# A change to a kernel

A Trainium2 kernel in raw Bass. Each change is traced through the code before it is run; then its result is given, and at the end why.

## The inputs

From the reference program:

~~~python
kernel_name = 'mk_early_fusion_embed_d1_tok_img512_r4_d51876'
~~~

The reference program's inputs, by name, type and shape:

~~~text
x: float32 [64, 96, 96, 3]
x_txt: int32 [64, 32]
L0_tok_conv_w: float32 [16, 16, 15, 128]
L0_tok_conv_b: float32 [128]
L0_tok_gamma: float32 [128]
L0_tok_beta: float32 [128]
L0_tok_dense_w: float32 [128, 128]
L0_tok_dense_b: float32 [128]
L0_txt_bin_embeddings: float32 [51, 128]
L0_txt_w1: float32 [1, 128]
L0_txt_b1: float32 [128]
L0_txt_w2: float32 [128, 128]
L0_txt_b2: float32 [128]
L0_attn_expand: float32 [128, 544]
L0_attn_project: float32 [256, 128]
L0_attn_position_bias_mult: float32 []
L0_ffn_gamma: float32 [128]
L0_ffn_beta: float32 [128]
L0_ffn_Wd: float32 [64, 128, 128]
L0_ffn_spline_bases: float32 [64, 128, 16]
L0_ffn_spline_slopes: float32 [64, 128, 16]
L0_ffn_Wu: float32 [64, 128, 128]
L0_ffn_scale: float32 [64]
~~~

## The kernel

This version passes the check below. Parts that the changes do not touch are left out, as marked.

~~~python
from contextlib import ExitStack
import numpy as np
import concourse.bass as bass
from concourse import mybir
F32 = mybir.dt.float32
BF16 = mybir.dt.bfloat16
I32 = mybir.dt.int32
ALU = mybir.AluOpType
ACT = mybir.ActivationFunctionType
AX = mybir.AxisListType
P = 128
D = 128
B = 64
IMG = 96
PATCH = 16
CH = 3
GRID_W = IMG // PATCH
S_IMG = GRID_W * GRID_W
S_TXT = 32
S = S_IMG + S_TXT
N = B * S
GB = 4
NG = B // GB
GI = GB * S_IMG
HI = GI // 2
GT = GB * S_TXT
GS = GB * S
WIN = PATCH + 2
KCH = 8
KP = (WIN * WIN - 4) * CH // KCH
BINS = 51
NB = BINS - 1
QK = 16
KOFF = 32
E = 64
CL = 8
TPC = E // CL
GRID = 16
T = N // P
TT = 2 * P
NT2 = N // TT
ST = 32
NTILE = -(-(E + (N - E) // ST) // 8) * 8
TI = 8
SI = TI * ST
NI = NTILE // TI
SLOTS = NTILE * ST
WROW = 2 * D + 2 * GRID
SIG_C = E // NG
EPS_TOK = 1e-3
EPS = 1e-5
HUGE = 3.0e38
RING = 4
WR = 4
ROW = 2 * D + 2
TOK, SCL = 2 * D, 2 * D + 1
def fixed(g):
    return isinstance(g, int)
def pipelined(eng, n, stages, unroll=2):
    stages = sorted(stages, key=lambda at: -at[0])
    depth = stages[0][0]
    head = -(-(depth + unroll) // unroll) * unroll
    rest = (n - head) // unroll * unroll + head
    def peeled(i):
        for lag, stage in stages:
            if 0 <= i - lag < n:
                stage(i - lag, (i - lag) % unroll)
    for i in range(head):
        peeled(i)
    with eng.Fori(head // unroll, rest // unroll) as turn:
        for u in range(unroll):
            for lag, stage in stages:
                stage(turn * unroll + (u - lag), (u - lag) % unroll)
    for i in range(rest, n + depth):
        peeled(i)
def free_again(eng, sem, g, slots):
    if not fixed(g) or g >= slots:
        eng.wait_ge(sem, g - slots + 1)
def spread_to(ap, dim, count):
    ap = ap.unsqueeze(dim)
    return ap.broadcast_to([count if i == dim else n for i, n in enumerate(ap.shape)])
def build(nc, t, out):
    with ExitStack() as ctx:
        def sb(name, shape, dt=F32):
            return ctx.enter_context(nc.sbuf_tensor(name, shape, dt))
        def sem(name):
            return ctx.enter_context(nc.semaphore(name))
        bank = [ctx.enter_context(nc.psum_tensor(f"bank{i}", [P, 512], F32)) for i in range(8)]
        slots = nc.dram_tensor("slots", (SLOTS, ROW), F32).ap()
        ident = sb("ident", [P, P])
        centre = sb("centre", [P, P])
        c128 = sb("c128", [P, 2])
        before = sb("before", [P, P], BF16)
        upto = sb("upto", [E, E], BF16)
        ones_bf = sb("ones_bf", [P, P], BF16)
        tie = sb("tie", [P, E])
        tile_no = sb("tile_no", [E, NTILE])
        rel = sb("rel", [S, S])
        causal = sb("causal", [S, S])
# ... lines 100 to 106 left out
        bins = sb("bins", [BINS, D])
        x_col = sb("x_col", [GT, NG], I32)
        is0 = sb("is0", [GT, NG])
        not0 = sb("not0", [GT, NG])
# ... lines 111 to 120 left out
        h2T = sb("h2T", [P, N])
        x_txt = h2T[:, 0:B * S_TXT].bitcast(I32)
        ctr1 = h2T
        ctr2 = nxT
# ... lines 125 to 132 left out
        LOOK = 2 * GRID // 2 * SI
# ... lines 134 to 145 left out
        keys = sb("keys", [P, 2, 2 * E])
        best = sb("best", [P, 2, 2])
        small = sb("small", [P, 2, 8])
        sig_sum = sb("sig_sum", [P, E])
        sig_tile = sb("sig_tile", [P, E])
        sig_clsum = sb("sig_clsum", [P, CL])
        sig_cl = sb("sig_cl", [P, CL])
        w_tile = sb("w_tile", [P, E], BF16)
        w_cl = sb("w_cl", [P, E], BF16)
        cnt = sb("cnt", [P, E], BF16)
        tot_i = sb("tot_i", [E, 2], I32)
        ntile = sb("ntile", [E, 2], BF16)
        ends = sb("ends", [E, 1])
        started = sb("started", [E, NTILE], BF16)
        owner = sb("owner", [P, NTILE], I32)
        base = sb("base", [P, E])
        slot_f = sb("slot_f", [P, T])
        slot_i = sb("slot_i", [P, T], I32)
        token_no = sb("token_no", [P, T], I32)
        scaled = sb("scaled", [P, 2, 2 * E])
        wts = sb("wts", [P, WR, TI, WROW])
        rows_in = sb("rows_in", [P, WR, 2, ROW])
        blank = rows_in[:, :, :, :].rearrange("p r a c -> p (r a) c")
        rows_out = sb("rows_out", [P, 2, 2, D])
        bits = h2T[:, 0:4 * SI].bitcast(I32).rearrange("p (b n) -> p b n", n=SI)
        plus1 = h2T[:, 4 * SI:5 * SI]
        cell_at = h2T[:, 5 * SI:6 * SI]
        below = h2T[:, 6 * SI:7 * SI]
        inside = h2T[:, 7 * SI:8 * SI]
        s_ld = {k: sem(f"ld_{k}") for k in ("const", "text", "image", "attn", "route")}
        s_patch = [sem(f"patch{i}") for i in range(RING)]
        names = """conv_used fold_done fold_step setup_step mask_ready
            hid_ready enc_mm enc_ready sim_mm top_ready exp_ready prob_step prob_ready pt_mm pt_ready
            emb_mm emb_ready txt_cols
            conv_mm conv_ready ctr_mm ctr_ready var_mm root_ready recip_ready spread_mm norm_ready
            dense_mm img_ready bias_mm bias_ready
            ctr1_mm ctr1_ready var1_mm root1_ready recip1_ready spread1_mm x1_ready nx1_ready hx_ready
            pre_mm gate_ready
            qk_mm q_ready k_ready lin_mm loc_ready vT_ready vt_mm v_ready s_mm soft_step sum_step shifted_ready
            expd_ready p_ready pp_mm pp_ready av_mm at_ready out_mm h2_ready
            ctr2_mm ctr2_ready var2_mm root2_ready recip2_ready spread2_mm x2_ready res_ready xf_ready sign_ready
            turn_mm xf_out res_out score_mm key_step choice_ready
            sig_used sig_red sig_step sig_ready
            cnt_ready scan_ready place_step route_mm route_dve owner_ready slots_ready zero_set zero_filled scattered scale_step
            turn3_mm x3_ready h3_mm cell_ready fill_ready wait_carried look_step spline_ready y_mm y_ready
            row_ready row_waited scale_ready numbered blank_set""".split()
        s = {name: sem(name) for name in names}
        s_sig = [sem(f"sig{i}") for i in range(WR)]
        s_rows = [sem(f"rows{i}") for i in range(WR)]
        s_wts = [sem(f"wts{i}") for i in range(WR)]
        s_stored = [sem(f"stored{i}") for i in range(WR)]
        COLS = dict(w1=0, b1=1, b2=2, conv_b=3, tok_gamma=4, tok_beta=5, dense_b=6, ffn_gamma=7, ffn_beta=8)
        def col(name):
            return cols[:, COLS[name]:COLS[name] + 1]
        def cols_of(g, width):
            return bass.ds(g * width, width)
        sig_buf = wts[:, :, 0:SIG_C, 0:D]
        block = ctx.enter_context(nc.Block())
        @block.sync
        def _(sp):
            sp.dma_start(x_txt[:, :], t["x_row"].partition_broadcast(P)).then_inc(s_ld["text"], 16)
            for name, dst in (("cols", cols), ("w2", w2), ("bins_t", bins_t), ("x_col", x_col), ("bins", bins)):
                sp.dma_start(dst[:, :], t[name]).then_inc(s_ld["text"], 16)
            sp.dma_start(ident[:, :], t["ident"]).then_inc(s_ld["const"], 16)
            sp.dma_start(centre[:, :], t["centre"]).then_inc(s_ld["const"], 16)
            sp.dma_start(c128[:, :], t["c128"]).then_inc(s_ld["const"], 16)
            sp.dma_start(eps[:, :], t["eps"]).then_inc(s_ld["const"], 16)
            sp.dma_start(w5, t["w5"]).then_inc(s_ld["image"], 16)
            sp.dma_start(dense[:, :], t["dense"]).then_inc(s_ld["image"], 16)
            def load_sig(c):
                if c >= WR:
                    sp.wait_ge(s["sig_red"], c - WR + 1)
                sp.dma_start(sig_buf[:, c % WR],
                             t["packs"][c * SIG_C:(c + 1) * SIG_C, :, 0:D].rearrange("e p h -> p e h")
                             ).then_inc(s_sig[c % WR], 16)
            for c in range(WR):
                load_sig(c)
            for g in range(NG):
                if g == RING:
                    for c in range(WR, NG):
                        load_sig(c)
                if g >= RING:
                    sp.wait_ge(s["conv_mm"], g - RING + 1)
                sp.dma_start(patches[:, g % RING], t["patches"][g]).then_inc(s_patch[g % RING], 16)
            sp.wait_ge(s["owner_ready"], 1)
            sp.wait_ge(s["sig_red"], NG)
            def load_packs(g, par):
                free_again(sp, s["y_mm"], g, WR)
                for j in range(TI):
                    e = sp.value_load(owner[0:1, bass.ds(g * TI + j, 1)], min_val=0, max_val=E - 1)
                    sp.dma_start(wts[:, par, j, :], t["packs"][bass.ds(e, 1)].rearrange("e p w -> (e p) w")
                                 ).then_inc(s_wts[par], 16)
            def load_rows(g, par):
                if fixed(g) and g == 0:
                    sp.wait_ge(s["scattered"], 16 * T)
                if not fixed(g) or g >= WR:
                    sp.wait_ge(s_stored[par], (g - par) * (32 // WR))
                sp.dma_start(rows_in[:, par],
                             slots[bass.ds(g * SI, SI), :].rearrange("(a p) c -> p a c", p=P)
                             ).then_inc(s_rows[par], 16)
            pipelined(sp, NI, [(0, load_packs), (1, load_rows)], unroll=WR)
            for k in range(WR):
                sp.wait_ge(s_stored[k], 32 * len(range(k, NI, WR)))
        @block.gpsimd
        def _(pool):
            for name, dst in (("before", before), ("upto", upto), ("ones_bf", ones_bf), ("tie", tie),
                              ("tile_no", tile_no), ("token_no", token_no)):
                pool.dma_start(dst[:, :], t[name]).then_inc(s_ld["route"], 16)
            pool.dma_start(scale_row[:, :], t["scale"].partition_broadcast(P)).then_inc(s_ld["route"], 16)
            pool.wait_ge(s_ld["image"], 32)
            for k in range(1, 5):
                if k > 1:
                    pool.wait_ge(s["fold_step"], k - 1)
                pool.tensor_tensor(w5[:, 0, :], w5[:, 0, :], w5[:, k, :], ALU.add
                                   ).then_inc(s["fold_step"] if k < 4 else s["fold_done"], 1)
            def add_norm(g, par):
                pool.wait_ge(s["x1_ready"], g + 1)
                here = hT[:, cols_of(g, TT)]
                pool.tensor_tensor(here, here, s_d[:, par, 0:TT], ALU.add).then_inc(s["hx_ready"], 1)
            pipelined(pool, NT2, [(3, add_norm)])
            pool.memset(blank, 0.0).then_inc(s["zero_set"], 1)
            pool.wait_ge(s["zero_set"], 1)
            pool.memset(blank[:, :, TOK:TOK + 1].bitcast(I32), N).then_inc(s["blank_set"], 1)
            pool.wait_ge(s["blank_set"], 1)
            some = P * 2 * WR
            for c in range(0, SLOTS, some):
                n = min(some, SLOTS - c)
                pool.dma_start(slots[c:c + n, :].rearrange("(p a) c -> p a c", p=P),
                               blank[:, 0:n // P, :]).then_inc(s["zero_filled"], 16)
            n_zero = -(-SLOTS // some)
            def add_res(g, par):
                pool.wait_ge(s["x2_ready"], g + 1)
                free_again(pool, s["turn_mm"], g, 2)
                pool.tensor_tensor(s_e[:, par, 0:TT], h2T[:, cols_of(g, TT)], s_d[:, par, 0:TT],
                                   ALU.add).then_inc(s["res_ready"], 1)
            pipelined(pool, NT2, [(4, add_res)])
            pool.wait_ge(s["zero_filled"], 16 * n_zero)
            pool.wait_ge(s["slots_ready"], 1)
            pool.wait_ge(s["res_out"], NT2)
            pool.wait_ge(s["scale_ready"], NT2)
            pool.wait_ge(s["numbered"], 1)
            for i in range(T):
                pool.indirect_dma_start(slots[:, :], bass.IndirectOffsetOnAxis(ap=slot_i[:, i:i + 1], axis=0),
                                        rows[:, i, :], None).then_inc(s["scattered"], 16)
            def store(g, par):
                pool.wait_ge(s["y_ready"], 2 * g + 2)
                here = rows_out[:, par % 2]
                pool.tensor_tensor(here, here, rows_in[:, par, :, D:2 * D], ALU.add).then_inc(s["row_ready"], 1)
                pool.wait_ge(s["row_ready"], g + 1)
                pool.sem_inc(s["row_waited"], 1)
                for a in range(2):
                    pool.indirect_dma_start(
                        out[:, :], bass.IndirectOffsetOnAxis(ap=rows_in[:, par, a, TOK:TOK + 1].bitcast(I32), axis=0),
                        here[:, a, :], None, bounds_check=N - 1, oob_is_err=False).then_inc(s_stored[par], 16)
            pipelined(pool, NI, [(2, store)], unroll=WR)
        @block.scalar
        def _(act):
            for name, dst in (("rel", rel), ("causal", causal), ("veil", veil), ("expand", expand)):
                act.dma_start(dst[:, :], t[name]).then_inc(s_ld["attn"], 16)
            act.dma_start(project[:, :, :], t["project"]).then_inc(s_ld["attn"], 16)
            act.dma_start(pbm[:, :], t["pbm"].partition_broadcast(P)).then_inc(s_ld["attn"], 16)
            act.wait_ge(s_ld["text"], 16 * 6)
            def hidden(g, par):
                free_again(act, s["enc_mm"], g, 2)
                act.activation(s_a[:, par, 0:GT], x_txt[:, cols_of(g, GT)], ACT.Relu, bias=col("b1"),
                               scale=col("w1")).then_inc(s["hid_ready"], 1)
            def encoded(g, par):
                act.wait_ge(s["enc_mm"], g + 1)
                free_again(act, s["sim_mm"], g, 2)
                act.activation(s_b[:, par, 0:GT], bank[0][:, 0:GT], ACT.Identity, bias=col("b2")
                               ).then_inc(s["enc_ready"], 1)
            def exps(g, par):
                act.wait_ge(s["top_ready"], g + 1)
                free_again(act, s["prob_ready"], g, 2)
                act.activation(s_c[:, par, 0:NB], bank[4 + par][:, 0:NB], ACT.Exp, bias=small[:, par, 0:1],
                               accum_out=small[:, par, 1:2]).then_inc(s["exp_ready"], 1)
            def embedded(g, par):
                act.wait_ge(s["emb_mm"], g + 1)
                act.activation(hT[:, cols_of(g, GS)].rearrange("p (b s) -> p b s", s=S)[:, :, S_IMG:S],
                               bank[3][:, 0:GT].rearrange("p (b s) -> p b s", s=S_TXT), ACT.Copy
                               ).then_inc(s["emb_ready"], 1)
            pipelined(act, NG, [(0, hidden), (1, encoded), (3, exps), (5, embedded)])
            def conv_out(g, par):
                act.wait_ge(s["conv_mm"], g + 1)
                free_again(act, s["ctr_mm"], g, 2)
                act.activation(s_a[:, par, 0:GI], bank[0][:, 0:GI], ACT.Identity, bias=col("conv_b")
                               ).then_inc(s["conv_ready"], 1)
            def centred(g, par):
                act.wait_ge(s["ctr_mm"], g + 1)
                free_again(act, s["norm_ready"], g, 2)
                act.activation(s_b[:, par, 0:GI], bank[1][:, 0:GI], ACT.Copy).then_inc(s["ctr_ready"], 1)
                act.activation(s_c[:, par, 0:GI], bank[1][:, 0:GI], ACT.Square).then_inc(s["ctr_ready"], 1)
            def root(g, par):
                act.wait_ge(s["var_mm"], g + 1)
                free_again(act, s["recip_ready"], g, 2)
                act.activation(roots[0:HI, par, 0:2], bank[2][0:HI, 0:2], ACT.Sqrt, bias=eps[0:HI, 0:1]
                               ).then_inc(s["root_ready"], 1)
            def image_out(g, par):
                act.wait_ge(s["dense_mm"], g + 1)
                act.activation(hT[:, cols_of(g, GS)].rearrange("p (b s) -> p b s", s=S)[:, :, 0:S_IMG],
                               bank[4][:, 0:GI].rearrange("p (b s) -> p b s", s=S_IMG), ACT.Identity,
                               bias=dense_bias[:, 0:1]).then_inc(s["img_ready"], 1)
# ... lines 348 to 350 left out
            act.wait_ge(s_ld["const"], 16 * 4)
            pipelined(act, NG, [(0, conv_out), (1, centred), (2, root), (4, image_out)])
            def centred1(g, par):
                act.wait_ge(s["ctr1_mm"], g + 1)
                act.activation(ctr1[:, cols_of(g, TT)], bank[0][:, 0:TT], ACT.Copy).then_inc(s["ctr1_ready"], 1)
                free_again(act, s["var1_mm"], g, 2)
                act.activation(s_c[:, par, 0:TT], bank[0][:, 0:TT], ACT.Square).then_inc(s["ctr1_ready"], 1)
            def root1(g, par):
                act.wait_ge(s["var1_mm"], g + 1)
                free_again(act, s["recip1_ready"], g, 2)
                v = bank[1][:, 0:2]
                act.activation(roots[:, par, 0:2], v, ACT.Sqrt, bias=eps[:, 1:2]).then_inc(s["root1_ready"], 1)
                act.activation(roots[:, par, 2:4], v, ACT.Sqrt, bias=eps[:, 2:3], scale=1.0 + EPS
                               ).then_inc(s["root1_ready"], 1)
            pipelined(act, NT2, [(0, centred1), (1, root1)])
            def gates(g, par):
                act.wait_ge(s["pre_mm"], g + 1)
                act.activation(gate_loc[:, cols_of(g, GS)], bank[4 + par][:, 0:GS], ACT.Gelu
                               ).then_inc(s["gate_ready"], 1)
                act.activation(gate_v[:, cols_of(g, GS)], bank[6 + par][:, 0:GS], ACT.Gelu
                               ).then_inc(s["gate_ready"], 1)
            pipelined(act, NG, [(0, gates)])
            def q_out(g, par):
                act.wait_ge(s["qk_mm"], g + 1)
                free_again(act, s["s_mm"], g, 2)
                act.activation(s_a[0:QK, par], bank[0][0:QK, 0:GS], ACT.Copy).then_inc(s["q_ready"], 1)
            def v_out(g, par):
                act.wait_ge(s["vt_mm"], g + 1)
                free_again(act, s["av_mm"], g, 2)
                act.activation(s_v[0:S, par], bank[3][0:S, :], ACT.Copy).then_inc(s["v_ready"], 1)
            def soft_exp(g, par):
                act.wait_ge(s["shifted_ready"], g + 1)
                act.activation(s_d[0:S, par], s_d[0:S, par], ACT.Exp).then_inc(s["expd_ready"], 1)
            def p_out(g, par):
                act.wait_ge(s["pp_mm"], g + 1)
                free_again(act, s["av_mm"], g, 2)
                act.activation(s_c[0:S, par], bank[5][0:S, 0:GS], ACT.Copy).then_inc(s["pp_ready"], 1)
            def attended(g, par):
                act.wait_ge(s["av_mm"], g + 1)
                free_again(act, s["out_mm"], g, 2)
                act.activation(s_e[:, par], bank[6][:, 0:GS], ACT.Copy).then_inc(s["at_ready"], 1)
            pipelined(act, NG, [(0, q_out), (2, soft_exp), (3, v_out), (4, p_out), (5, attended)])
            def centred2(g, par):
                act.wait_ge(s["ctr2_mm"], g + 1)
                act.activation(ctr2[:, cols_of(g, TT)], bank[0][:, 0:TT], ACT.Copy).then_inc(s["ctr2_ready"], 1)
                free_again(act, s["var2_mm"], g, 2)
                act.activation(s_c[:, par, 0:TT], bank[0][:, 0:TT], ACT.Square).then_inc(s["ctr2_ready"], 1)
            def root2(g, par):
                act.wait_ge(s["var2_mm"], g + 1)
                free_again(act, s["recip2_ready"], g, 2)
                v = bank[1][:, 0:2]
                act.activation(roots[:, par, 0:2], v, ACT.Sqrt, bias=eps[:, 1:2]).then_inc(s["root2_ready"], 1)
                act.activation(roots[:, par, 2:4], v, ACT.Sqrt, bias=eps[:, 2:3], scale=1.0 + EPS
                               ).then_inc(s["root2_ready"], 1)
            def affine(g, par):
                act.wait_ge(s["x2_ready"], g + 1)
                free_again(act, s["turn_mm"], g, 2)
                act.activation(s_c2[:, par], s_xn[:, par], ACT.Identity, bias=col("ffn_beta"),
                               scale=col("ffn_gamma")).then_inc(s["xf_ready"], 1)
                act.wait_ge(s["xf_ready"], g + 1)
                act.activation(signs[:, par], s_c2[:, par], ACT.Sign).then_inc(s["sign_ready"], 1)
            def turned(g, par):
                act.wait_ge(s["turn_mm"], g + 1)
                pair = rows[:, bass.ds(g * 2, 2), :]
                act.activation(pair[:, :, 0:D], bank[4][:, 0:TT].rearrange("p (i d) -> p i d", d=D), ACT.Copy
                               ).then_inc(s["xf_out"], 1)
                act.activation(pair[:, :, D:2 * D], bank[5][:, 0:TT].rearrange("p (i d) -> p i d", d=D), ACT.Copy
                               ).then_inc(s["res_out"], 1)
            s_xn = s_v[:, :, 0:TT]
            s_c2 = s_a[:, :, 0:TT]
            pipelined(act, NT2, [(0, centred2), (1, root2), (4, affine), (6, turned)])
            def x_out(g, par):
                act.wait_ge(s["turn3_mm"], g + 1)
                free_again(act, s["h3_mm"], g, 2)
                act.activation(s_a[:, par % 2, 0:SI], bank[0][:, 0:SI], ACT.Copy).then_inc(s["x3_ready"], 1)
            def cell(g, par):
                act.wait_ge(s["h3_mm"], g + 1)
                free_again(act, s["spline_ready"], g, 2)
                act.activation(s_b[:, par % 2, 0:SI], bank[1][:, 0:SI], ACT.Sigmoid).then_inc(s["cell_ready"], 1)
            def fill(g, par):
                for a in range(2):
                    tab = wts[:, par, :, 2 * D + a * GRID:2 * D + (a + 1) * GRID:2]
                    act.activation(look[:, par % 2, a].rearrange("p k (j n) -> p k j n", n=ST),
                                   spread_to(tab.rearrange("p j k -> p k j"), 3, ST),
                                   ACT.Copy).then_inc(s["fill_ready"], 1)
            def y_out(g, par):
                act.wait_ge(s["y_mm"], g + 1)
                if not fixed(g) or g >= 2:
                    before_last = (par - 2) % WR
                    act.wait_ge(s_stored[before_last], (g - 2 - before_last) * (32 // WR) + 32)
                for a in range(2):
                    act.activation(rows_out[:, par % 2, a], bank[2][:, a * D:(a + 1) * D], ACT.Copy,
                                   scale=rows_in[:, par, a, SCL:SCL + 1]).then_inc(s["y_ready"], 1)
            pipelined(act, NI, [(0, x_out), (0, cell), (0, fill), (2, y_out)], unroll=WR)
        @block.tensor
        def _(pe):
            def mm(o, l, r, start=True, stop=True):
                return pe.matmul(o, l, r, start=start, stop=stop)
            pe.wait_ge(s_ld["text"], 16 * 6)
            pe.wait_ge(s_ld["const"], 16 * 4)
            def encode(g, par):
                pe.wait_ge(s["hid_ready"], g + 1)
                free_again(pe, s["enc_ready"], g, 1)
                mm(bank[0][:, 0:GT], w2[:, :], s_a[:, par, 0:GT]).then_inc(s["enc_mm"], 1)
            def similar(g, par):
                pe.wait_ge(s["enc_ready"], g + 1)
                free_again(pe, s["exp_ready"], g, 2)
                mm(bank[4 + par][:, 0:NB], s_b[:, par, 0:GT], bins_t[:, :]).then_inc(s["sim_mm"], 1)
            def turn_p(g, par):
                pe.wait_ge(s["prob_ready"], g + 1)
                free_again(pe, s["pt_ready"], g, 1)
                pe.transpose(bank[2][:, 0:GT], s_d[:, par, 0:P], ident[:, :]).then_inc(s["pt_mm"], 1)
            def embed(g, par):
                pe.wait_ge(s["pt_ready"], g + 1)
                free_again(pe, s["emb_ready"], g, 1)
                mm(bank[3][:, 0:GT], bins[:, :], s_e[0:BINS, par, 0:GT]).then_inc(s["emb_mm"], 1)
            pipelined(pe, NG, [(0, encode), (2, similar), (4, turn_p), (5, embed)])
            pe.wait_ge(s_ld["image"], 32)
            pe.wait_ge(s["emb_ready"], NG)
# ... lines 470 to 472 left out
            def conv(g, par):
                r = par % RING
                pe.wait_ge(s_patch[r], (g - par) * (16 // RING) + 16)
                free_again(pe, s["conv_ready"], g, 1)
                for k in range(KCH):
                    last = mm(bank[0][:, 0:GI], folded[:, k, :], patches[:, r, k, :], k == 0, k == KCH - 1)
                last.then_inc(s["conv_mm"], 1)
            def centre_y(g, par):
                pe.wait_ge(s["conv_ready"], g + 1)
                if not fixed(g) or g >= 1:
                    pe.wait_ge(s["ctr_ready"], 2 * g)
                mm(bank[1][:, 0:GI], centre[:, :], s_a[:, par % 2, 0:GI]).then_inc(s["ctr_mm"], 1)
            def variance(g, par):
                pe.wait_ge(s["ctr_ready"], 2 * g + 2)
                free_again(pe, s["root_ready"], g, 1)
                for j in range(2):
                    last = mm(bank[2][0:HI, j:j + 1], s_c[:, par % 2, j * HI:(j + 1) * HI], c128[:, 0:1])
                last.then_inc(s["var_mm"], 1)
            def spread(g, par):
                pe.wait_ge(s["recip_ready"], g + 1)
                free_again(pe, s["norm_ready"], g, 1)
                for j in range(2):
                    last = mm(bank[3][:, j * HI:(j + 1) * HI],
                              recips[0:HI, par % 2, j:j + 1].broadcast_to([HI, P]), ident[0:HI, 0:HI])
                last.then_inc(s["spread_mm"], 1)
            def dense_mm(g, par):
                pe.wait_ge(s["norm_ready"], g + 1)
                free_again(pe, s["img_ready"], g, 1)
                mm(bank[4][:, 0:GI], dense[:, :], s_d[:, par % 2, 0:GI]).then_inc(s["dense_mm"], 1)
            pipelined(pe, NG, [(0, conv), (1, centre_y), (2, variance), (3, spread), (4, dense_mm)], unroll=RING)
            pe.wait_ge(s["img_ready"], NG)
            def centre_h(g, par):
                if not fixed(g) or g >= 1:
                    pe.wait_ge(s["ctr1_ready"], 2 * g)
                mm(bank[0][:, 0:TT], centre[:, :], hT[:, cols_of(g, TT)]).then_inc(s["ctr1_mm"], 1)
            def variance1(g, par):
                pe.wait_ge(s["ctr1_ready"], 2 * g + 2)
                if not fixed(g) or g >= 1:
                    pe.wait_ge(s["root1_ready"], 2 * g)
                for j in range(2):
                    last = mm(bank[1][:, j:j + 1], s_c[:, par, j * P:(j + 1) * P], c128[:, 0:1])
                last.then_inc(s["var1_mm"], 1)
# ... lines 515 to 525 left out
            def gate_mm(g, par):
                if not fixed(g) or g >= 2:
                    pe.wait_ge(s["gate_ready"], 2 * g - 2)
                mm(bank[4 + par][:, 0:GS], expand[:, 2 * P:3 * P], nxT[:, cols_of(g, GS)])
                mm(bank[6 + par][:, 0:GS], expand[:, 3 * P:4 * P], nxT[:, cols_of(g, GS)]
                   ).then_inc(s["pre_mm"], 1)
# ... lines 532 to 555 left out
            def turn_probs(g, par):
                pe.wait_ge(s["p_ready"], g + 1)
                free_again(pe, s["pp_ready"], g, 1)
                for j in range(GB):
                    at = slice(j * S, (j + 1) * S)
                    last = pe.transpose(bank[5][0:S, at], s_g[0:S, par, at], ident[0:S, 0:S])
                last.then_inc(s["pp_mm"], 1)
# ... lines 563 to 570 left out
            def project_mm(g, par):
                pe.wait_ge(s["at_ready"], g + 1)
                free_again(pe, s["h2_ready"], g, 1)
                mm(bank[7][:, 0:GS], project[:, 0, :], gate_loc[:, cols_of(g, GS)], True, False)
                mm(bank[7][:, 0:GS], project[:, 1, :], s_e[:, par], False, True).then_inc(s["out_mm"], 1)
            pipelined(pe, NG, [(0, qk_lin), (2, values_scores), (4, turn_probs), (5, attend), (6, project_mm)])
            pe.wait_ge(s["h2_ready"], NG)
            pe.wait_ge(s["sig_ready"], 1)
            def centre_2(g, par):
                if not fixed(g) or g >= 1:
                    pe.wait_ge(s["ctr2_ready"], 2 * g)
                mm(bank[0][:, 0:TT], centre[:, :], h2T[:, cols_of(g, TT)]).then_inc(s["ctr2_mm"], 1)
            def variance2(g, par):
                pe.wait_ge(s["ctr2_ready"], 2 * g + 2)
                if not fixed(g) or g >= 1:
                    pe.wait_ge(s["root2_ready"], 2 * g)
                for j in range(2):
                    last = mm(bank[1][:, j:j + 1], s_c[:, par, j * P:(j + 1) * P], c128[:, 0:1])
                last.then_inc(s["var2_mm"], 1)
# ... lines 590 to 597 left out
            def turn_score(g, par):
# ... lines 599 to 601 left out
                free_again(pe, s["res_out"], g, 1)
                if not fixed(g) or g >= 1:
                    pe.wait_ge(s["key_step"], 2 * g - 1)
                for j in range(2):
                    at = slice(j * P, (j + 1) * P)
                    mm(bank[6][:, j * E:(j + 1) * E], signs[:, par, at], w_cl[:, :], True, False)
                    mm(bank[6][:, j * E:(j + 1) * E], signs[:, par, at], w_tile[:, :], False, True
                       ).then_inc(s["score_mm"], 1)
                for j in range(2):
                    at = slice(j * P, (j + 1) * P)
                    pe.transpose(bank[4][:, at], s_a[:, par, at], ident[:, :])
                    last = pe.transpose(bank[5][:, at], s_e[:, par, at], ident[:, :])
                last.then_inc(s["turn_mm"], 1)
            pipelined(pe, NT2, [(0, centre_2), (1, variance2), (3, spread2), (5, turn_score)])
            pe.wait_ge(s["cnt_ready"], 1)
            pe.wait_ge(s_ld["route"], 16 * 7)
            mm(bank[0][0:E, 0:1], cnt[:, :], ones_bf[:, 0:1]).then_inc(s["route_mm"], 1)
            pe.wait_ge(s["route_dve"], 3)
            mm(bank[1][:, 0:E], ntile[:, 1:2].broadcast_to([E, P]), before[0:E, 0:E], True, False)
            mm(bank[1][:, 0:E], before[:, :], cnt[:, :], False, True)
            mm(bank[2][0:E, 0:1], upto[:, :], ntile[:, 0:1]).then_inc(s["route_mm"], 1)
            pe.wait_ge(s["route_dve"], 5)
            mm(bank[3][:, 0:NTILE], ones_bf[0:E, :], started[:, :]).then_inc(s["route_mm"], 1)
            pe.wait_ge(s["res_out"], NT2)
            def turn_rows(g, par):
                pe.wait_ge(s_rows[par], (g - par) * (16 // WR) + 16)
                free_again(pe, s["x3_ready"], g, 1)
                for a in range(2):
                    last = pe.transpose(bank[0][:, a * P:(a + 1) * P], rows_in[:, par, a, 0:D], ident[:, :])
                last.then_inc(s["turn3_mm"], 1)
            def down(g, par):
                pe.wait_ge(s_wts[par], (g - par) * (16 * TI // WR) + 16 * TI)
                pe.wait_ge(s["x3_ready"], g + 1)
                free_again(pe, s["cell_ready"], g, 1)
                for j in range(TI):
                    at = slice(j * ST, (j + 1) * ST)
                    last = mm(bank[1][:, at], wts[:, par, j, 0:D], s_a[:, par % 2, at])
                last.then_inc(s["h3_mm"], 1)
            def up(g, par):
                pe.wait_ge(s["spline_ready"], g + 1)
                if not fixed(g) or g >= 1:
                    pe.wait_ge(s["y_ready"], 2 * g)
                for j in range(TI):
                    a, q = j // 4, j % 4
                    last = mm(bank[2][q * ST:(q + 1) * ST, a * D:(a + 1) * D],
                              s_c[:, par % 2, j * ST:(j + 1) * ST], wts[:, par, j, D:2 * D])
                last.then_inc(s["y_mm"], 1)
            pipelined(pe, NI, [(0, turn_rows), (0, down), (2, up)], unroll=WR)
        @block.vector
        def _(dve):
            dve.wait_ge(s_ld["text"], 16 * 6)
            dve.tensor_scalar(is0[:, :], x_col[:, :], 0.0, None, ALU.is_equal).then_inc(s["setup_step"], 1)
            dve.tensor_scalar(not0[:, :], x_col[:, :], 0.0, None, ALU.not_equal).then_inc(s["setup_step"], 1)
            dve.wait_ge(s["setup_step"], 2)
            dve.memset(s_d[:, :, BINS:P], 0.0).then_inc(s["setup_step"], 1)
            dve.wait_ge(s["setup_step"], 3)
            def top(g, par):
                dve.wait_ge(s["sim_mm"], g + 1)
                dve.tensor_reduce(small[:, par, 0:1], bank[4 + par][:, 0:NB], AX.X, ALU.max, negate=True
                                  ).then_inc(s["top_ready"], 1)
            def probs(g, par):
                dve.wait_ge(s["exp_ready"], g + 1)
                free_again(dve, s["pt_mm"], g, 2)
# ... lines 665 to 670 left out
            def p_out(g, par):
                dve.wait_ge(s["pt_mm"], g + 1)
                free_again(dve, s["emb_mm"], g, 2)
                dve.tensor_copy(s_e[0:BINS, par, 0:GT], bank[2][0:BINS, 0:GT]).then_inc(s["pt_ready"], 1)
            def sum_wd(g, par):
                dve.wait_ge(s_sig[par], (g - par) * (16 // WR) + 16)
                dve.tensor_reduce(sig_sum[:, bass.ds(g * SIG_C, SIG_C)], sig_buf[:, par], AX.X, ALU.add
                                  ).then_inc(s["sig_red"], 1)
            pipelined(dve, NG, [(2, lambda g, par: top(g, par % 2)), (3, lambda g, par: probs(g, par % 2)),
                                (4, lambda g, par: p_out(g, par % 2)), (4, sum_wd)], unroll=WR)
            dve.wait_ge(s["sig_red"], NG)
            def sign_of(dst, src, scratch):
                n = sign_of.n
                dve.tensor_scalar(scratch, src, 0.0, None, ALU.is_lt).then_inc(s["sig_step"], 1)
                dve.tensor_scalar(dst, src, 0.0, None, ALU.is_gt).then_inc(s["sig_step"], 1)
                dve.wait_ge(s["sig_step"], n + 2)
                dve.tensor_tensor(dst, dst, scratch, ALU.subtract).then_inc(s["sig_step"], 1)
                dve.wait_ge(s["sig_step"], n + 3)
                sign_of.n = n + 4
# ... lines 690 to 695 left out
            sign_of(sig_cl[:, :], sig_clsum[:, :], scr[:, 0:CL])
            dve.tensor_scalar(w_tile[:, :], sig_tile[:, :], float(TPC), None, ALU.mult).then_inc(s["sig_step"], 1)
            dve.tensor_scalar(w_cl[:, :].rearrange("p (c j) -> p c j", j=TPC),
                              spread_to(sig_cl[:, :], 2, TPC), CL * 4096.0, None, ALU.mult
                              ).then_inc(s["sig_ready"], 1)
            dve.wait_ge(s["sig_ready"], 1)
# ... lines 702 to 708 left out
            def recip(g, par):
                dve.wait_ge(s["root_ready"], g + 1)
                free_again(dve, s["spread_mm"], g, 2)
                dve.reciprocal(recips[0:HI, par, 0:2], roots[0:HI, par, 0:2]).then_inc(s["recip_ready"], 1)
            def norm(g, par):
                dve.wait_ge(s["spread_mm"], g + 1)
                dve.wait_ge(s["ctr_ready"], 2 * g + 2)
                free_again(dve, s["dense_mm"], g, 2)
                dve.scalar_tensor_tensor(out=s_d[:, par, 0:GI], in0=s_b[:, par, 0:GI], scalar=col("tok_gamma"),
                                         in1=bank[3][:, 0:GI], op0=ALU.mult, op1=ALU.mult
                                         ).then_inc(s["norm_ready"], 1)
            pipelined(dve, NG, [(2, recip), (3, norm)])
            def recip1(g, par):
                dve.wait_ge(s["root1_ready"], 2 * g + 2)
                free_again(dve, s["spread1_mm"], g, 2)
                dve.reciprocal(recips[:, par, 0:4], roots[:, par, 0:4]).then_inc(s["recip1_ready"], 1)
# ... lines 725 to 767 left out
            def add_out(g, par):
                dve.wait_ge(s["out_mm"], g + 1)
                dve.tensor_tensor(h2T[:, cols_of(g, GS)], hT[:, cols_of(g, GS)], bank[7][:, 0:GS], ALU.add
                                  ).then_inc(s["h2_ready"], 1)
            pipelined(dve, NG, [(0, kv), (2, shifted), (3, normalised), (6, add_out)])
            def recip2(g, par):
                dve.wait_ge(s["root2_ready"], 2 * g + 2)
                free_again(dve, s["spread2_mm"], g, 2)
                dve.reciprocal(recips[:, par, 0:4], roots[:, par, 0:4]).then_inc(s["recip2_ready"], 1)
# ... lines 777 to 784 left out
            def choose(g, par):
# ... lines 786 to 796 left out
                dve.tensor_tensor(mine, onehot[:, :, bass.ds(g * 2, 2)].rearrange("p e i -> p i e"),
                                  spread_to(scale_row[:, :], 1, 2), ALU.mult).then_inc(s["scale_step"], 1)
                dve.wait_ge(s["scale_step"], g + 1)
                dve.tensor_reduce(rows[:, bass.ds(g * 2, 2), SCL], mine, AX.X, ALU.add).then_inc(s["scale_ready"], 1)
            dve.wait_ge(s_ld["route"], 16 * 7)
            dve.tensor_copy(rows[:, :, TOK].bitcast(I32), token_no[:, :]).then_inc(s["numbered"], 1)
            pipelined(dve, NT2, [(1, recip2), (3, norm2), (6, choose)])
            dve.wait_ge(s["choice_ready"], NT2)
            with nc.allow_low_precision("counts up to T are exact in bfloat16"):
                dve.tensor_reduce(cnt[:, :], onehot, AX.X, ALU.add).then_inc(s["cnt_ready"], 1)
            flat = hT[:, 0:E * T]
            dve.tensor_tensor_scan(upto_here, flat, flat, 0.0, ALU.add, ALU.max).then_inc(s["scan_ready"], 1)
            dve.wait_ge(s["route_mm"], 1)
            dve.tensor_scalar(tot_i[:, 0:1], bank[0][0:E, 0:1], float(ST - 1), None, ALU.add
                              ).then_inc(s["route_dve"], 1)
            dve.wait_ge(s["route_dve"], 1)
            dve.tensor_scalar(tot_i[:, 1:2], tot_i[:, 0:1], ST.bit_length() - 1, None, ALU.arith_shift_right
                              ).then_inc(s["route_dve"], 1)
            dve.wait_ge(s["route_dve"], 2)
            dve.tensor_copy(ntile[:, 0:1], tot_i[:, 1:2])
            dve.tensor_scalar(ntile[:, 1:2], tot_i[:, 1:2], float(ST), None, ALU.mult).then_inc(s["route_dve"], 1)
            dve.wait_ge(s["route_mm"], 2)
            dve.tensor_copy(ends[:, :], bank[2][0:E, 0:1]).then_inc(s["route_dve"], 1)
            dve.wait_ge(s["route_dve"], 4)
            dve.tensor_scalar(started[:, :], tile_no[:, :], ends[:, 0:1], None, ALU.is_ge
                              ).then_inc(s["route_dve"], 1)
            dve.wait_ge(s["scan_ready"], 1)
            ends_here = upto_here.rearrange("p (e i) -> p e i", i=T)[:, 0:E - 1, T - 1]
            dve.tensor_copy(base[:, 0:1], bank[1][:, 0:1]).then_inc(s["place_step"], 1)
            dve.tensor_tensor(base[:, 1:E], bank[1][:, 1:E], ends_here, ALU.subtract).then_inc(s["place_step"], 1)
            dve.wait_ge(s["place_step"], 2)
            def by_expert(ap):
                return ap.rearrange("p (e i) -> p e i", i=T)
            dve.tensor_tensor(by_expert(place_of), by_expert(upto_here), spread_to(base[:, :], 2, T), ALU.add
                              ).then_inc(s["place_step"], 1)
            dve.wait_ge(s["place_step"], 3)
            dve.tensor_tensor(weighed, place_of, flat, ALU.mult).then_inc(s["place_step"], 1)
            dve.wait_ge(s["place_step"], 4)
            dve.tensor_reduce(slot_f[:, :], by_expert(weighed).rearrange("p e i -> p i e"), AX.X, ALU.add
                              ).then_inc(s["place_step"], 1)
            dve.wait_ge(s["place_step"], 5)
            dve.tensor_scalar(slot_i[:, :], slot_f[:, :], -1.0, None, ALU.add).then_inc(s["slots_ready"], 1)
            dve.wait_ge(s["route_mm"], 3)
            dve.tensor_scalar(owner[:, :], bank[3][:, 0:NTILE], float(E - 1), None, ALU.min
                              ).then_inc(s["owner_ready"], 1)
            LEVELS = GRID.bit_length() - 1
            def predicated_after(count):
                dve.wait_ge(s["look_step"], count)
                dve.sem_inc(s["wait_carried"], 1)
            low = 23 - LEVELS
            steps = LEVELS + 4
            def spline(g, par):
                dve.wait_ge(s["fill_ready"], 2 * g + 2)
                dve.wait_ge(s["cell_ready"], g + 1)
# ... lines 851 to 853 left out
                for b in range(LEVELS):
                    dve.tensor_scalar(bits[:, b, :], plus1.bitcast(I32), 1 << (low + b), None, ALU.bitwise_and)
                dve.tensor_scalar(cell_at.bitcast(I32), plus1.bitcast(I32), -(1 << low), None, ALU.bitwise_and
                                  ).then_inc(s["look_step"], 1)
                dve.wait_ge(s["look_step"], steps * g + 2)
                dve.scalar_tensor_tensor(out=below, in0=cell_at, scalar=1.0, in1=x, op0=ALU.subtract,
                                         op1=ALU.subtract).then_inc(s["look_step"], 1)
                for a in range(2):
                    tab = wts[:, par, :, 2 * D + a * GRID + 1:2 * D + (a + 1) * GRID:2]
                    last = dve.copy_predicated(
                        table[:, a].rearrange("p k (j n) -> p k j n", n=ST),
                        spread_to(bits[:, 0, :].rearrange("p (j n) -> p j n", n=ST), 1, GRID // 2),
                        spread_to(tab.rearrange("p j k -> p k j"), 3, ST))
                last.then_inc(s["look_step"], 1)
                for b in range(1, LEVELS):
                    predicated_after(steps * g + 3 + b)
                    step = 1 << b
                    both = table.rearrange("p a k n -> p (a k) n")
                    lo, hi = both[:, 0::step, :], both[:, step // 2::step, :]
                    dve.copy_predicated(lo, spread_to(bits[:, b, :], 1, lo.shape[1]), hi
                                        ).then_inc(s["look_step"], 1)
                dve.wait_ge(s["look_step"], steps * g + 3 + LEVELS)
                dve.scalar_tensor_tensor(out=inside, in0=table[:, 1, 0], scalar=-float(GRID), in1=below,
                                         op0=ALU.mult, op1=ALU.mult).then_inc(s["look_step"], 1)
                dve.wait_ge(s["look_step"], steps * g + 4 + LEVELS)
                free_again(dve, s["y_mm"], g, 2)
                dve.tensor_tensor(s_c[:, half, 0:SI], table[:, 0, 0], inside, ALU.add
                                  ).then_inc(s["spline_ready"], 1)
            pipelined(dve, NI, [(1, spline)], unroll=WR)
def _layout(x, x_txt, L0_tok_conv_w, L0_tok_conv_b, L0_tok_gamma, L0_tok_beta, L0_tok_dense_w, L0_tok_dense_b,
            L0_txt_bin_embeddings, L0_txt_w1, L0_txt_b1, L0_txt_w2, L0_txt_b2, L0_attn_expand, L0_attn_project,
            L0_attn_position_bias_mult, L0_ffn_gamma, L0_ffn_beta, L0_ffn_Wd, L0_ffn_spline_bases,
            L0_ffn_spline_slopes, L0_ffn_Wu, L0_ffn_scale):
    a = np.asarray
    keep = [i * WIN + j for i in range(WIN) for j in range(WIN)
            if not (i in (0, WIN - 1) and j in (0, WIN - 1))]
    px = np.pad(a(x), ((0, 0), (1, 1), (1, 1), (0, 0)))
    rows = [px[:, i:i + IMG:PATCH, j:j + IMG:PATCH, :][:, 0:GRID_W, 0:GRID_W] for i in range(WIN) for j in range(WIN)]
    win = np.stack([rows[k] for k in keep])
    win = win.transpose(0, 4, 1, 2, 3).reshape(KCH, KP, NG, GI)
    patches = np.ascontiguousarray(win.transpose(2, 1, 0, 3))
    w = a(L0_tok_conv_w)
    w5 = np.zeros((5, WIN, WIN, CH, D), np.float32)
    for k, (di, dj) in enumerate(((0, 0), (0, -1), (0, 1), (-1, 0), (1, 0))):
        w5[k, 1 + di:1 + di + PATCH, 1 + dj:1 + dj + PATCH] = w[:, :, k * CH:(k + 1) * CH, :]
    w5 = w5.reshape(5, WIN * WIN, CH, D)[:, keep].reshape(5, KCH, KP, D)
    w5 = np.ascontiguousarray(w5.transpose(2, 0, 1, 3)).reshape(KP, 5, KCH * D)
    bins = a(L0_txt_bin_embeddings)
    vectors = (a(L0_txt_w1)[0], L0_txt_b1, L0_txt_b2, L0_tok_conv_b, L0_tok_gamma, L0_tok_beta, L0_tok_dense_b,
               L0_ffn_gamma, L0_ffn_beta)
    ex = a(L0_attn_expand)
    qk = np.zeros((D, 64), np.float32)
    qk[:, 0:QK] = ex[:, 0:QK]
    qk[:, KOFF:KOFF + QK] = ex[:, QK:2 * QK]
    expand = np.concatenate([ex[:, 2 * QK:], qk], axis=1)
    packs = np.concatenate([a(L0_ffn_Wd).transpose(0, 2, 1), a(L0_ffn_Wu).transpose(0, 2, 1),
                            a(L0_ffn_spline_bases), a(L0_ffn_spline_slopes)], axis=2)
    at = np.arange(S)
    e = np.arange(E)
    bf = mybir.dt.np(BF16)
    return dict(
        patches=patches, w5=w5, w2=a(L0_txt_w2), bins=bins, bins_t=bins[1:].T, cols=np.stack([a(v) for v in vectors], 1),
        x_row=a(x_txt).reshape(B * S_TXT), x_col=a(x_txt).reshape(NG, GT).T, dense=a(L0_tok_dense_w),
        expand=expand, project=a(L0_attn_project).reshape(2, P, D).transpose(1, 0, 2),
        pbm=a(L0_attn_position_bias_mult).reshape(1), scale=a(L0_ffn_scale), packs=packs,
        ident=np.eye(P, dtype=np.float32),
        centre=(np.eye(P) - 1.0 / P).astype(np.float32),
        c128=np.tile(np.array([1.0 / P, 1.0], np.float32), (P, 1)),
        eps=np.tile(np.array([EPS_TOK, EPS, EPS * EPS], np.float32), (P, 1)),
        rel=(at[None, :] - at[:, None]).astype(np.float32),
        causal=(at[None, :] <= at[:, None]).astype(np.float32),
        veil=np.where(at[None, :] <= at[:, None], 0.0, -HUGE).astype(np.float32),
        before=np.triu(np.ones((P, P)), 1).astype(bf), upto=np.triu(np.ones((E, E))).astype(bf),
        ones_bf=np.ones((P, P)).astype(bf),
        tie=np.tile(((CL - 1 - e // TPC) * 4096 + (TPC - 1 - e % TPC)).astype(np.float32), (P, 1)),
        token_no=np.arange(N, dtype=np.int32).reshape(T, P).T,
        tile_no=np.tile(np.arange(NTILE, dtype=np.float32), (E, 1)),
    )
def kernel(**inputs):
# ... lines 933 to 936 left out
    t = {k[3:]: nc.dram_tensor(k, v.shape, mybir.dt.from_np(v.dtype), kind="ExternalInput").ap()
         for k, v in arrays.items()}
    out = nc.dram_tensor("out", (N, D), F32, kind="ExternalOutput").ap()
    build(nc, t, out)
    r = run_bass_kernel_spmd(nc, [arrays], core_ids=[0])
    return r.results[0]["out"].reshape(B, S, D)
~~~

## The check

Each version is built for the chip and then run in the instruction-level simulator with its race detector on. The run must end, and the outputs must be finite and agree with the reference within bounds. A version can fail by a data race, a semaphore race, a deadlock, NaN or inf, wrong values, a read of memory that it has not written, or a refusal by the build. The simulator fills memory that was never written with NaN and refuses most reads of bytes that still belong to an earlier tile.

## Change 1, to the kernel above

~~~diff
--- before.py
+++ after.py
@@ -44,6 +44,7 @@
 TI = 8
 SI = TI * ST
 NI = NTILE // TI
+NI_SURE = -(-(N // ST) // TI)
 SLOTS = NTILE * ST
 WROW = 2 * D + 2 * GRID
 SIG_C = E // NG
@@ -56,11 +57,11 @@
 TOK, SCL = 2 * D, 2 * D + 1
 def fixed(g):
     return isinstance(g, int)
-def pipelined(eng, n, stages, unroll=2):
+def pipelined(eng, n, stages, unroll=2, sure=None):
     stages = sorted(stages, key=lambda at: -at[0])
     depth = stages[0][0]
     head = -(-(depth + unroll) // unroll) * unroll
-    rest = (n - head) // unroll * unroll + head
+    rest = ((sure or n) - head) // unroll * unroll + head
     def peeled(i):
         for lag, stage in stages:
             if 0 <= i - lag < n:
@@ -76,6 +77,14 @@
 def free_again(eng, sem, g, slots):
     if not fixed(g) or g >= slots:
         eng.wait_ge(sem, g - slots + 1)
+def where_used(eng, tiles, stage):
+    def run(g, par):
+        if not fixed(g) or g < NI_SURE:
+            stage(g, par)
+        else:
+            with eng.If(tiles > g * TI):
+                stage(g, par)
+    return run
 def spread_to(ap, dim, count):
     ap = ap.unsqueeze(dim)
     return ap.broadcast_to([count if i == dim else n for i, n in enumerate(ap.shape)])
@@ -158,6 +167,7 @@
         ends = sb("ends", [E, 1])
         started = sb("started", [E, NTILE], BF16)
         owner = sb("owner", [P, NTILE], I32)
+        used = sb("used", [P, 1], I32)
         base = sb("base", [P, E])
         slot_f = sb("slot_f", [P, T])
         slot_i = sb("slot_i", [P, T], I32)
@@ -186,7 +196,7 @@
             ctr2_mm ctr2_ready var2_mm root2_ready recip2_ready spread2_mm x2_ready res_ready xf_ready sign_ready
             turn_mm xf_out res_out score_mm key_step choice_ready
             sig_used sig_red sig_step sig_ready
-            cnt_ready scan_ready place_step route_mm route_dve owner_ready slots_ready zero_set zero_filled scattered scale_step
+            cnt_ready scan_ready place_step route_mm route_dve used_ready owner_ready slots_ready zero_set zero_filled scattered scale_step
             turn3_mm x3_ready h3_mm cell_ready fill_ready wait_carried look_step spline_ready y_mm y_ready
             row_ready row_waited scale_ready numbered blank_set""".split()
         s = {name: sem(name) for name in names}
@@ -243,9 +253,14 @@
                 sp.dma_start(rows_in[:, par],
                              slots[bass.ds(g * SI, SI), :].rearrange("(a p) c -> p a c", p=P)
                              ).then_inc(s_rows[par], 16)
-            pipelined(sp, NI, [(0, load_packs), (1, load_rows)], unroll=WR)
-            for k in range(WR):
-                sp.wait_ge(s_stored[k], 32 * len(range(k, NI, WR)))
+            sp.wait_ge(s["used_ready"], 1)
+            tiles = sp.value_load(used[0:1, 0:1], min_val=NI_SURE * TI - TI + 1, max_val=NTILE)
+            pipelined(sp, NI, [(0, where_used(sp, tiles, load_packs)), (1, where_used(sp, tiles, load_rows))],
+                      unroll=WR, sure=NI_SURE)
+            def stored(g, par):
+                sp.wait_ge(s_stored[par], 32 * (g // WR + 1))
+            for g in range(NI_SURE - WR, NI):
+                where_used(sp, tiles, stored)(g, g % WR)
         @block.gpsimd
         def _(pool):
             for name, dst in (("before", before), ("upto", upto), ("ones_bf", ones_bf), ("tie", tie),
@@ -297,7 +312,9 @@
                     pool.indirect_dma_start(
                         out[:, :], bass.IndirectOffsetOnAxis(ap=rows_in[:, par, a, TOK:TOK + 1].bitcast(I32), axis=0),
                         here[:, a, :], None, bounds_check=N - 1, oob_is_err=False).then_inc(s_stored[par], 16)
-            pipelined(pool, NI, [(2, store)], unroll=WR)
+            pool.wait_ge(s["used_ready"], 1)
+            tiles = pool.value_load(used[0:1, 0:1], min_val=NI_SURE * TI - TI + 1, max_val=NTILE)
+            pipelined(pool, NI, [(2, where_used(pool, tiles, store))], unroll=WR, sure=NI_SURE)
         @block.scalar
         def _(act):
             for name, dst in (("rel", rel), ("causal", causal), ("veil", veil), ("expand", expand)):
@@ -441,7 +458,10 @@
                 for a in range(2):
                     act.activation(rows_out[:, par % 2, a], bank[2][:, a * D:(a + 1) * D], ACT.Copy,
                                    scale=rows_in[:, par, a, SCL:SCL + 1]).then_inc(s["y_ready"], 1)
-            pipelined(act, NI, [(0, x_out), (0, cell), (0, fill), (2, y_out)], unroll=WR)
+            act.wait_ge(s["used_ready"], 1)
+            tiles = act.value_load(used[0:1, 0:1], min_val=NI_SURE * TI - TI + 1, max_val=NTILE)
+            pipelined(act, NI, [(lag, where_used(act, tiles, stage)) for lag, stage in
+                                ((0, x_out), (0, cell), (0, fill), (2, y_out))], unroll=WR, sure=NI_SURE)
         @block.tensor
         def _(pe):
             def mm(o, l, r, start=True, stop=True):
@@ -619,6 +639,7 @@
             pe.wait_ge(s["route_dve"], 3)
             mm(bank[1][:, 0:E], ntile[:, 1:2].broadcast_to([E, P]), before[0:E, 0:E], True, False)
             mm(bank[1][:, 0:E], before[:, :], cnt[:, :], False, True)
+            mm(bank[7][:, 0:1], ones_bf[0:E, :], ntile[:, 0:1])
             mm(bank[2][0:E, 0:1], upto[:, :], ntile[:, 0:1]).then_inc(s["route_mm"], 1)
             pe.wait_ge(s["route_dve"], 5)
             mm(bank[3][:, 0:NTILE], ones_bf[0:E, :], started[:, :]).then_inc(s["route_mm"], 1)
@@ -646,7 +667,10 @@
                     last = mm(bank[2][q * ST:(q + 1) * ST, a * D:(a + 1) * D],
                               s_c[:, par % 2, j * ST:(j + 1) * ST], wts[:, par, j, D:2 * D])
                 last.then_inc(s["y_mm"], 1)
-            pipelined(pe, NI, [(0, turn_rows), (0, down), (2, up)], unroll=WR)
+            pe.wait_ge(s["used_ready"], 1)
+            tiles = pe.value_load(used[0:1, 0:1], min_val=NI_SURE * TI - TI + 1, max_val=NTILE)
+            pipelined(pe, NI, [(lag, where_used(pe, tiles, stage)) for lag, stage in
+                               ((0, turn_rows), (0, down), (2, up))], unroll=WR, sure=NI_SURE)
         @block.vector
         def _(dve):
             dve.wait_ge(s_ld["text"], 16 * 6)
@@ -820,6 +844,7 @@
             dve.wait_ge(s["route_dve"], 4)
             dve.tensor_scalar(started[:, :], tile_no[:, :], ends[:, 0:1], None, ALU.is_ge
                               ).then_inc(s["route_dve"], 1)
+            dve.tensor_copy(used[:, :], bank[7][:, 0:1]).then_inc(s["used_ready"], 1)
             dve.wait_ge(s["scan_ready"], 1)
             ends_here = upto_here.rearrange("p (e i) -> p e i", i=T)[:, 0:E - 1, T - 1]
             dve.tensor_copy(base[:, 0:1], bank[1][:, 0:1]).then_inc(s["place_step"], 1)
@@ -879,7 +904,9 @@
                 free_again(dve, s["y_mm"], g, 2)
                 dve.tensor_tensor(s_c[:, half, 0:SI], table[:, 0, 0], inside, ALU.add
                                   ).then_inc(s["spline_ready"], 1)
-            pipelined(dve, NI, [(1, spline)], unroll=WR)
+            dve.wait_ge(s["used_ready"], 1)
+            tiles = dve.value_load(used[0:1, 0:1], min_val=NI_SURE * TI - TI + 1, max_val=NTILE)
+            pipelined(dve, NI, [(1, where_used(dve, tiles, spline))], unroll=WR, sure=NI_SURE)
 def _layout(x, x_txt, L0_tok_conv_w, L0_tok_conv_b, L0_tok_gamma, L0_tok_beta, L0_tok_dense_w, L0_tok_dense_b,
             L0_txt_bin_embeddings, L0_txt_w1, L0_txt_b1, L0_txt_w2, L0_txt_b2, L0_attn_expand, L0_attn_project,
             L0_attn_position_bias_mult, L0_ffn_gamma, L0_ffn_beta, L0_ffn_Wd, L0_ffn_spline_bases,
~~~

### Trace

1. Hunks in diff order.
- `NI_SURE`: new constant.
- `pipelined(..., sure=None)`: `rest` computed from `sure or n`.
- `where_used`: wraps a stage in `eng.If(tiles > g * TI)` for fixed `g >= NI_SURE`.
- `used` [P, 1] I32 in SBUF; semaphore `used_ready`.
- sync: wait, `value_load`, wrapped `load_packs` and `load_rows`, final `s_stored` waits rewritten.
- gpsimd, scalar, tensor, vector: wait, `value_load`, wrapped last pipelines.
- tensor: matmul into `bank[7][:, 0:1]`.
- vector: `tensor_copy(used, bank[7][:, 0:1])` with `used_ready` +1.

2. Constants. N = 64*68 = 4352, T = 34. NTILE = 64 + 4288//32 = 198, rounded up to 200. NI = 25. N//ST = 136, so NI_SURE = 17. The value_load bounds are 17*8-8+1 = 129 and 200. The sum of ceil(n_e/32) over experts is at least 136 and at most 198, so the value lies inside the bounds. Group 16 starts at tile 128 < 136, so it is always used and may be unconditional.

3. Does a symbolic `g` ever reach a group that needs a guard? For depth 1, head = ceil(5/4)*4 = 8; for depth 2, ceil(6/4)*4 = 8. rest = (17-8)//4*4+8 = 16. The Fori turns are 2 and 3, i = 8..15, and the largest g is 15, below 17. Peeled i then runs from 16 to 25 (depth 1) or 26 (depth 2) against `n` = 25, so g = 24 is still reached. Earlier calls pass no `sure` and keep `n`. The comprehension passes `stage` as an argument of `where_used`, so no late binding occurs.

4. Is the tile count right? `ntile[:, 0:1]` holds the tiles per expert in bf16, each at most 136, exact below 256. `mm(bank[7][:, 0:1], ones_bf[0:E, :], ntile[:, 0:1])` contracts 64 partitions, M = 128, one column, giving the total on every partition in fp32. Both operands are bf16 SBUF starting at partition 0. The copy converts an integral fp32 from PSUM to I32 in SBUF, legal on VectorE. start=True gives a first_mm over bank 7, so old bits there are cleared and the result is not an accumulation.

5. Who writes `ntile[:, 0:1]` before the read? `dve.tensor_copy(ntile[:, 0:1], ...)` precedes the `tensor_scalar` that brings `route_dve` to 3, in a strict-FIFO engine, and PE waits for 3. Column 0 is then read by the new matmul and by the `upto` matmul behind the same wait.

6. Is bank 7 free? Its printed earlier users are `gate_mm` and `gates` (bank 6+par), `project_mm` and `add_out`. PE waits `h2_ready` NG before centre_2, which closes project_mm and add_out. Gate reads happen on ScalarE earlier than `at_ready`, on which project_mm depends. `spread2`, `turn_score` and `norm2` are partly left out; a use of bank 7 there would still lie before `choice_ready` NT2 on VectorE, which precedes `cnt_ready`, which PE awaits before any routing matmul. No printed later matmul writes bank 7: routing writes banks 0 to 3, the tile loop banks 0 to 2. The groups in banks 1 and 2 are separate zero regions.

7. Can the VectorE copy read bank 7 too early? The matmul carries no increment, but the next one, into bank 2, raises `route_mm` to 2. The Trainium skill's TensorE page states that matmuls start and complete in program order. VectorE has `wait_ge(route_mm, 2)` before `ends`, hence before the new copy. Meanwhile PE may write bank 3, a different bank. Closed.

8. Neighbours of the copy on VectorE: `started` is written just before and read only by PE behind `route_dve` 5; `used` is a separate buffer, so no read after write exists between the two. The increment of `used_ready` is on the copy itself, and VectorE later waits for it before its own `value_load`. Every one of the five engines has `wait_ge(s["used_ready"], 1)` ahead of its load. Nothing writes `used` again.

9. Do the new waits form a cycle? `used_ready` needs `route_mm` 2 and `route_dve` 4, both before PE's wait. ScalarE reaches its wait after finishing the NT2 pipeline, which `choice_ready` relies on. GpSimd waits after its scatters, which need `slots_ready`; that needs only VectorE work after the copy. SP waits already behind `owner_ready`. No engine holds back something `used_ready` needs.

10. Do the counts agree when groups are skipped? Take tiles = 150: g = 17 (150 > 136) and 18 (150 > 144) run; g = 19 (150 > 152 false) and later are skipped, on all engines. The predicate is monotone in g and equal everywhere. Within g = 18: SP load_rows waits `s_stored[2] >= 16*8 = 128`, four stores (2, 6, 10, 14) at 32 each. PE waits `s_rows[2] >= 16*4+16 = 80`, five loads. `s_wts[2] >= 16*32+128 = 640` = 5*128. `y_ready` for `up` is 36 = 2*18. No stage waits on a group later than its own, so skipping 19..24 strands nobody. At tiles = 198, g = 24 runs since 198 > 192.

11. Does a read depend on a wait inside another If? `fill` has no wait of its own; `cell` of the same g waits `h3_mm`, which follows the packs' semaphore, and has the same condition and precedes it in the stable sort. Both run or neither does. `look_step` thresholds use steps*g and only a tail is dropped. The If of x_out(17) at i = 17 precedes unconditional y_out(16) at i = 18, but y_out(16) has immediate offsets and wait values, needing nothing from the skipped body.

12. Final waits on SP: g = 13..24, `32 * (g // 4 + 1)`. g = 13: 128 on slot 1 (stores 1, 5, 9, 13); g = 16: 160 on slot 0; g = 17: 160 on slot 1 if used; g = 24: 224 on slot 0, seven stores. Could the 128 on slot 1 be met by mixed increments of stores 13 and 17? Store 17 needs rows loaded by SP only after `s_stored[1] >= 128`, so no overlap. Every used group's stores are awaited.

13. Do skipped groups lose output? Slots hold tokens only in the experts' tiles, all numbered below `tiles`; the rest carry token number N, beyond `bounds_check=N - 1`. Nothing is lost. SBUF grows by a few bytes and semaphores are about 134 of the 256 on the core, of which some are reserved.

14. The residual doubt is in `value_load` and `If` on PE, ScalarE, VectorE and GpSimd; the printed code used a load only on SP. The Trainium skill gives each engine its own sequencer with control instructions but does not describe the builder's handling. No printed line shows an illegality. The riskiest new access is VectorE's read of `bank[7]`, closed by `wait_ge(route_mm, 2)` and in-order matmuls; the skipped tail is closed by the shared monotone predicate. The forecast is a pass.

Verdict before the run: it passes the check (chance of passing: 84 in 100).

### Result

The version passed the check.

## Why change 1 passed

A near version failed with a data race:

~~~text
PsumBankConflict: PSUM bank conflict (core 0): PE WRITE(bank4) and the earlier Activation READ(bank4) both use PSUM bank 4, partitions 0-31, and nothing orders them: the earlier instruction is Activation instruction #466 and engine PE is only synchronized with Activation instructions through #465.
Prior Instruction I-4205 : ACT Activation wait:S[turn_mm]>=17 out=[dt.float32@gates_all_set+8256:[[8772, 128], [258, 2], [1, 128]]] in=[dt.float32@bank4_set:[[512, 128], [1, 256]], 0, 1, 0] func=ActivationFunctionType.Copy  update:S[xf_out]++1
[cut]
~~~

From that version to this one:

~~~diff
--- before.py
+++ after.py
@@ -640,5 +640,5 @@
             mm(bank[1][:, 0:E], ntile[:, 1:2].broadcast_to([E, P]), before[0:E, 0:E], True, False)
             mm(bank[1][:, 0:E], before[:, :], cnt[:, :], False, True)
-            mm(bank[4][:, 0:1], ones_bf[0:E, :], ntile[:, 0:1])
+            mm(bank[7][:, 0:1], ones_bf[0:E, :], ntile[:, 0:1])
             mm(bank[2][0:E, 0:1], upto[:, :], ntile[:, 0:1]).then_inc(s["route_mm"], 1)
             pe.wait_ge(s["route_dve"], 5)
@@ -845,5 +845,5 @@
             dve.tensor_scalar(started[:, :], tile_no[:, :], ends[:, 0:1], None, ALU.is_ge
                               ).then_inc(s["route_dve"], 1)
-            dve.tensor_copy(used[:, :], bank[4][:, 0:1]).then_inc(s["used_ready"], 1)
+            dve.tensor_copy(used[:, :], bank[7][:, 0:1]).then_inc(s["used_ready"], 1)
             dve.wait_ge(s["scan_ready"], 1)
             ends_here = upto_here.rearrange("p (e i) -> p e i", i=T)[:, 0:E - 1, T - 1]
~~~

The easiest place to break was the scratch bank of the new total. PE issues `mm(bank[7][:, 0:1], ones_bf[0:E, :], ntile[:, 0:1])` before its `pe.wait_ge(s["res_out"], NT2)`, so ScalarE's last `turned` may still be reading.

The near version wrote `bank[4][:, 0:1]` there. Its message names Activation #466, which waits `turn_mm` >= 17 (NT2 = 4352/256 = 17), reads bank 4 and raises `xf_out`. PE was synchronized only through #465. No printed PE wait before that matmul covers this read. `cnt_ready` orders VectorE's work, not this ScalarE copy.

Bank 7 is free of that reader. The printed ScalarE stages of the same pipeline read banks 0, 1, 4 and 5. The last printed reader of bank 7 is `add_out` on VectorE, closed by `pe.wait_ge(s["h2_ready"], NG)`. The copy into `used` follows `dve.wait_ge(s["route_mm"], 2)`, and the Trainium skill's TensorE page has matmuls complete in program order.

The deciding rule comes from the message, and the PSUM page agrees: two engines on one bank and quadrant must be ordered. Bank 4 has 512 columns, and touching only column 0 does not help.

The trace in hindsight. The forecast was right. Step 6 decided it, with step 7 for the copy. Its conclusion is right, but one ground that it gives is false as written.

Step 6 rested partly on left-out lines: "a use of bank 7 there would still lie before `choice_ready`". That holds for a VectorE reader, but it is false for any use whatever: the near run shows a ScalarE reader in that pipeline, the last `turned`, that nothing orders before the routing matmul. The missing support is printed: `centred2`, `root2`, `affine` and `turned` never read bank 7.

The recounts hold: NI_SURE 17, `rest` 16, largest symbolic g 15, final waits 128, 160 and 224, and 134 semaphores. The pass settles for the checker step 14's doubt about `value_load` and `If` on the other engines; it settles nothing about the chip.

To carry over. When a change adds a matmul into a borrowed PSUM bank, list the bank's last reader on each engine and find the wait on the writing engine that covers it. A wait on VectorE's later result need not cover ScalarE's final evacuation copy.
